# A change to a kernel

A Trainium2 kernel in Tile. Each change is traced through the code before it is run; then its result is given, and at the end why.

## The inputs

From the reference program:

~~~python
kernel_name = 'mk_macaron_d1_jaxref_r8_0da64a'
_drawn_inputs = setup_inputs
def setup_inputs(seed: int=0):
    np.random.seed(seed)
    _w = jnp.asarray
    def _L0_attn_setup():
        import jax, jax.numpy as jnp
        import numpy as np
        BATCH, SEQ, D_EMBED, N_HEADS, D_HEAD = (1, 256, 128, 16, 64)
        MASK_VAL = 10000000000.0
        key = jax.random.key(seed)
        ks = jax.random.split(key, 5)
        s = 1.0 / np.sqrt(D_EMBED).astype(np.float32)
        return {'x': jax.random.normal(ks[0], (BATCH, SEQ, D_EMBED), jnp.float32), 'W_Q': jax.random.normal(ks[1], (N_HEADS, D_HEAD, D_EMBED), jnp.float32) * s, 'W_K': jax.random.normal(ks[2], (N_HEADS, D_HEAD, D_EMBED), jnp.float32) * s, 'W_V': jax.random.normal(ks[3], (N_HEADS, D_HEAD, D_EMBED), jnp.float32) * s, 'W_O': jax.random.normal(ks[4], (N_HEADS, D_EMBED, D_HEAD), jnp.float32) * s}
    _L0_attn_in = _L0_attn_setup()
    def _L0_ffn_setup():
        import jax, jax.numpy as jnp
        import numpy as np
        NEG_INF = jnp.float32(-1000000000.0)
        def _router(x, Wr, br, top_k=2):
            logits = jnp.einsum('bsd,de->bse', x, Wr) + br
            _, top_idx = jax.lax.top_k(logits, top_k)
            num_experts = logits.shape[-1]
            mask = jnp.any(top_idx[..., None] == jnp.arange(num_experts), axis=-2)
            sparse_logits = jnp.where(mask, logits, NEG_INF)
            weights = jax.nn.softmax(sparse_logits, axis=-1)
            return (weights, top_idx, mask)
        key = jax.random.key(seed)
        ks = jax.random.split(key, 8)
        B, S, D, E, H = (4, 256, 128, 8, 512)
        sd = 1.0 / np.sqrt(D)
        sh = 1.0 / np.sqrt(H)
        x = jax.random.normal(ks[0], (B, S, D), dtype=jnp.float32)
        Wr = jax.random.normal(ks[1], (D, E), dtype=jnp.float32) * sd
        br = jnp.zeros((E,), dtype=jnp.float32)
        W1 = jax.random.normal(ks[2], (E, D, H), dtype=jnp.float32) * sd
        b1 = jnp.zeros((E, H), dtype=jnp.float32)
        W2 = jax.random.normal(ks[3], (E, H, D), dtype=jnp.float32) * sh
        b2 = jnp.zeros((E, D), dtype=jnp.float32)
        return {'x': x, 'Wr': Wr, 'br': br, 'W1': W1, 'b1': b1, 'W2': W2, 'b2': b2}
    _L0_ffn_in = _L0_ffn_setup()
    _d = {'L0_attn_x': _L0_attn_in['x'], 'L0_attn_W_Q': _L0_attn_in['W_Q'], 'L0_attn_W_K': _L0_attn_in['W_K'], 'L0_attn_W_V': _L0_attn_in['W_V'], 'L0_attn_W_O': _L0_attn_in['W_O'], 'L0_ffn_Wr': _L0_ffn_in['Wr'], 'L0_ffn_br': _L0_ffn_in['br'], 'L0_ffn_W1': _L0_ffn_in['W1'], 'L0_ffn_b1': _L0_ffn_in['b1'], 'L0_ffn_W2': _L0_ffn_in['W2'], 'L0_ffn_b2': _L0_ffn_in['b2']}
    _x0 = _d['L0_attn_x']
    _d['L0_attn_x'] = jax.random.normal(jax.random.fold_in(jax.random.key(seed), 1), (8, 512, 128), dtype=_x0.dtype)
    del _x0
    return _d
def setup_inputs(seed=0):
    import zlib
    import numpy as np
    out = dict(_drawn_inputs(seed))
    spreads = {'L0_ffn_br': (0.0, 0.1), 'L0_ffn_b1': (0.0, 0.1), 'L0_ffn_b2': (0.0, 0.1)}
    factors = {}
    for name, (base, spread) in spreads.items():
        noise = np.random.default_rng([zlib.crc32(name.encode()), seed]).standard_normal(out[name].shape)
        drawn = base * np.exp(spread * noise) if base else spread * noise
        out[name] = jnp.asarray(drawn.astype(out[name].dtype))
    for name, factor in factors.items():
        out[name] = (out[name] * factor).astype(out[name].dtype)
    return out
~~~

## The kernel

This version passes the check below. Parts that the changes do not touch are left out, as marked.

~~~python
from contextlib import ExitStack, contextmanager, nullcontext
import concourse.bass as bass
import concourse.tile as tile
from concourse import bass_isa, mybir
from concourse._compat import with_exitstack
F32 = mybir.dt.float32
F16 = mybir.dt.float16
BF = mybir.dt.bfloat16
I32 = mybir.dt.int32
AF = mybir.ActivationFunctionType
ALU = mybir.AluOpType
AX = mybir.AxisListType
PSUM = bass.MemoryType.PSUM
DRAM = bass.MemoryType.DRAM
NB, SEQ, D = 8, 512, 128
NH, DH = 16, 64
NE, HID = 8, 512
TS = SEQ // 128
WCOLS = 4 * HID
EPS = 1e-5
NEG = -1e9
PSC = 2.0 ** 14
LIFT = 14 * 0.6931471805599453
PAIRS = ((0, 0), (1, 0), (0, 1))
FIRST, LAST = 0, NB - 1
FFN1 = [[1, 2], [3, 4, 5, 6, 7]]
FFN2 = [[0, 1, 2], [3, 4], [5, 6]]
ROOM = {"a": [[1, 2], [0, 1, 2], [5, 6]], "b": [[3, 4, 5, 6, 7], [3, 4]]}
AHEAD = 4
def drain(steps):
    for _ in steps:
        pass
class Kernel:
    def __init__(self, ctx, tc, a):
        self.ctx, self.tc, self.nc, self.a = ctx, tc, tc.nc, a
        self.groups = self.turn = 0
        self.wdma = []
        self.pool_gate = None
        self.queued = {}
        self.pulse = []
    def pool(self, name, bufs, **kw):
        return self.ctx.enter_context(self.tc.tile_pool(name=name, bufs=bufs, **kw))
    def constants(self):
        nc = self.nc
        c = self.pool("const", 1)
        self.c = c
        self.lift = c.tile([128, 2], F32, name="lift")
        nc.vector.memset(self.lift[:, 0:1], 2.0 ** 3)
        nc.vector.memset(self.lift[:, 1:2], 2.0 ** 12)
        self.zero = c.tile([128, 2 * D], F16, name="zero")
        nc.vector.memset(self.zero, 0.0)
        maskf = c.tile([128, 128], F32, name="maskf")
# ... lines 53 to 57 left out
        self.mask = c.tile([128, 512], BF, name="mask")
        nc.vector.memset(self.mask, 0.0)
        nc.vector.tensor_copy(self.mask[:, 384:], maskf)
        low = c.tile([128, 128], F32, name="low")
# ... lines 62 to 66 left out
        self.lowb = c.tile([128, 128], BF, name="lowb")
        nc.vector.tensor_copy(self.lowb, low)
        self.onesb = c.tile([128, 128], BF, name="onesb")
        nc.vector.memset(self.onesb, 1.0)
        self.center = c.tile([128, 128], F32, name="center")
# ... lines 72 to 76 left out
        self.onesp = c.tile([1, 128], F32, name="onesp")
        nc.vector.memset(self.onesp, 1.0 / D)
        self.r8 = c.tile([128, NE], F32, name="r8")
        for e in range(NE):
            nc.vector.memset(self.r8[:, e : e + 1], float(NE - e))
        self.tri = c.tile([128, NE, NE], F32, name="tri")
        nc.vector.memset(self.tri, 0.0)
        self.tri128 = c.tile([128, NE, NE], F32, name="tri128")
# ... lines 85 to 89 left out
        ji = c.tile([24, 64], I32, name="ji")
        nc.gpsimd.iota(ji, pattern=[[1, 64]], base=0, channel_multiplier=0)
        self.jf = c.tile([24, 64], F32, name="jf")
        nc.vector.tensor_copy(self.jf, ji)
        pi = c.tile([24, 1], I32, name="pi")
        nc.gpsimd.iota(pi, pattern=[[0, 1]], base=0, channel_multiplier=1)
        self.later = c.tile([24, 2], F32, name="later")
# ... lines 97 to 101 left out
        self.pf = c.tile([24, 1], F32, name="pf")
        nc.vector.tensor_copy(self.pf, pi)
        nc.vector.tensor_scalar(pi, pi, NE - 2, None, ALU.bitwise_and)
        pe = c.tile([24, 1], F32, name="pe")
        nc.vector.tensor_copy(pe, pi)
        self.pair = c.tile([24, NE // 2], F32, name="pair")
# ... lines 108 to 111 left out
        self.one_hot = c.tile([3 * NE, NE], BF, name="one_hot")
        nc.vector.tensor_scalar(self.one_hot, self.jf[:, 0:NE], self.pf, None, ALU.is_equal)
        self.pick = c.tile([3 * NE, NE], BF, name="pick")
# ... lines 115 to 117 left out
    def warm_up(self):
        ps = self.mtile([128, 2 * D], "ps_0")
        for _ in range(20):
            self.nc.tensor.matmul(ps, lhsT=self.zero[:, 0:D], rhs=self.zero, start=True, stop=True)
    def pools(self):
        self.small = self.pool("small", 4)
        self.mid = self.pool("mid", 2)
        self.xp = self.pool("x", 5)
        self.rowp = self.pool("rows", 7)
        self.pm = self.pool("pm", 2, space=PSUM)
        self.psS = self.pool("psS", 2, space=PSUM)
        self.psH = self.pool("psH", 1, space=PSUM)
        self.psZ = self.pool("psZ", 1, space=PSUM)
        self.pyf = self.pool("pyf", 1, space=PSUM)
        self.routep = self.pool("routep", 1)
        self.top = self.pool("top", 1)
        self.bx = self.pool("bx", 2)
        self.bw = self.pool("bw", 5)
        self.bh = self.pool("bh", 4)
        self.by = self.pool("by", 2)
        self.gp = self.pool("gp", 3)
        self.dram = self.pool("dram", 1, space=DRAM)
        self.x = {}
        self.x2d = self.dram.tile([NB, 128, TS, D], F32, name="x2d")
        self.A = self.c.tile([128, 2, NH, D], F16, name="A")
        self.wv = self.c.tile([128, 2, NH * DH], F16, name="wvs")
        self.wo = self.c.tile([128, 2, 8, D], F16, name="wos")
        self.room = {
            k: self.dram.tile([max(8 * len(p) + NE - 1 for p in v) * 128, 2 * D], F16, name="xs" + k)
            for k, v in ROOM.items()
        }
    def mtile(self, shape, name):
        return self.pm.tile(shape, F32, name=name, tag="m")
    def rtile(self, shape, name):
        if self.wide:
            return self.mtile(shape, name)
        return self.htile(shape, name)
    def htile(self, shape, name):
        self.turn ^= 1
        return self.psH.tile(shape, F32, name=name, tag=f"h{self.turn}")
    def all_max(self, cols, name):
        ar = self.c.tile([128, cols.shape[1]], F32, name=name + "ar")
        self.nc.gpsimd.partition_all_reduce(ar, cols, 128, bass_isa.ReduceOp.max)
        return ar
    def powers(self, m, p, r):
        nc = self.nc
        nc.vector.tensor_scalar(m, m, 2.0 ** -100, None, ALU.max)
        nc.vector.tensor_scalar(
            p.bitcast(I32), m.bitcast(I32), 0x7F800000, None, ALU.bitwise_and
        )
        nc.vector.reciprocal(r, p)
    def split(self, hi, lo, w, scale):
        nc = self.nc
        nc.scalar.activation(hi, w, AF.Copy, scale=scale)
        nc.vector.scalar_tensor_tensor(lo, w, scale, hi, ALU.mult, ALU.subtract)
    def load_x(self, b, again=False):
        t = self.xp.tile([128, TS, D], F32, name="x")
        src = self.x2d[b] if again else self.a["x"][b].rearrange("(t p) d -> p t d", p=128)
        self.nc.sync.dma_start(out=t, in_=src)
        self.x[b] = t
    def load_weights(self, st):
        nc, a = self.nc, self.a
        w = {}
        w["wr"] = st.tile([128, NE], F32, name="wr")
        w["br"] = st.tile([1, NE], F32, name="br")
        w["b1"] = st.tile([3 * NE, HID], F32, name="b1")
        w["b2"] = st.tile([3 * NE, D], F32, name="b2")
        nc.sync.dma_start(out=w["wr"], in_=a["Wr"])
        nc.sync.dma_start(out=w["br"], in_=a["br"])
        nc.sync.dma_start(out=w["b1"], in_=a["b1"].unsqueeze(0).to_broadcast([3, NE, HID]))
        nc.sync.dma_start(out=w["b2"], in_=a["b2"].unsqueeze(0).to_broadcast([3, NE, D]))
        w["w1"] = [st.tile([128, 2, HID], F32, name=f"w1{g}", tag=f"w1{g}") for g in range(4)]
        w["w2"] = [st.tile([128, 2, 4, D], F32, name=f"w2{g}") for g in range(4)]
        self.load_pair(w, 0)
        return w
    def load_pair(self, w, g):
        nc, a, e = self.nc, self.a, slice(2 * g, 2 * g + 2)
        nc.sync.dma_start(out=w["w1"][g], in_=a["W1"][e].rearrange("e d h -> d e h"))
        nc.sync.dma_start(
            out=w["w2"][g], in_=a["W2"][e].rearrange("e (q p) d -> p e q d", p=128)
        )
    def load_more_weights(self, st, w):
        nc, a = self.nc, self.a
        w["wq"] = st.tile([DH, NH, D], F32, name="wq")
        w["wk"] = st.tile([DH, NH, D], F32, name="wk")
        nc.sync.dma_start(out=w["wq"], in_=a["WQ"].rearrange("a h e -> h a e"))
        nc.sync.dma_start(out=w["wk"], in_=a["WK"].rearrange("a h e -> h a e"))
    def load_last_weights(self, st, w):
        nc, a = self.nc, self.a
        w["wv"] = st.tile([128, NH * DH], F32, name="wv", tag="w10")
        w["wo"] = st.tile([128, 8, D], F32, name="wo", tag="w11")
        nc.sync.dma_start(out=w["wv"], in_=a["WV"])
        nc.sync.dma_start(out=w["wo"], in_=a["WO"].rearrange("(g p) e -> p g e", p=128))
    def maximum(self, out, src):
        self.nc.vector.tensor_reduce(out, src, AX.X, ALU.max, apply_absolute_value=True)
    def third(self, k, parts, w):
        nc = self.nc
        nc.scalar.copy(parts, w)
        if k < 2:
            nc.vector.scalar_tensor_tensor(
                w, parts, self.later[:, k : k + 1], w, ALU.mult, ALU.add
            )
    def bound(self, out, junk, w):
        return self.nc.scalar.activation(junk, w, AF.Abs, accum_out=out).ins
    def first_steps(self, st, w, ends):
        nc, c = self.nc, self.c
        self.wd = self.dram.tile([NE, 128, WCOLS], F16, name="wd")
        w["st"] = [st.tile([128, 2, WCOLS], F16, name=f"wst{g}") for g in range(4)]
        w["b1s"] = st.tile([3 * NE, HID], BF, name="b1s")
        w["b1m"] = st.tile([128, 1], F32, name="b1m")
        w["hot"] = [c.tile([3 * NE, 2], BF, name=f"hot{g}") for g in range(4)]
        self.b2 = c.tile([3 * NE, D], BF, name="b2s")
        self.u_y = c.tile([128, 4], F32, name="u_y")
        s_y = c.tile([128, 4], F32, name="s_y")
# ... lines 232 to 242 left out
        mx = st.tile([128, 2], F32, name="mxr")
# ... lines 244 to 248 left out
        p = c.tile([128, 1], F32, name="p_r")
        s = c.tile([128, 1], F32, name="s_r")
        self.powers(m[:, 0:1], p, s)
        nc.vector.tensor_scalar(s, s, 2.0 ** 5, None, ALU.mult)
        self.u_r = c.tile([128, 1], F32, name="u_r")
        nc.vector.tensor_scalar(self.u_r, p, 2.0 ** -7, None, ALU.mult)
        self.wr = c.tile([128, 2, NE], F16, name="wrs")
        self.split(self.wr[:, 0, :], self.wr[:, 1, :], ps, s)
    def pair_weights(self, st, w, g):
        nc, c, wst = self.nc, self.c, w["st"][g]
        mx = st.tile([128, 2], F32, name="mx", bufs=2)
# ... lines 260 to 275 left out
        p = c.tile([128, 2], F32, name=f"p_f{g}")
        s = c.tile([128, 2], F32, name=f"s_f{g}")
# ... lines 278 to 303 left out
    def pairs_done(self, w):
        nc, K = self.nc, 3 * NE
        v = self.c.tile([K, 4], F32, name="syv")
        nc.vector.tensor_tensor(v, self.pair, w["sy"][0:K, :], ALU.mult)
        self.s_y = self.c.tile([K, 1], F32, name="sye")
        nc.vector.tensor_reduce(self.s_y, v, AX.X, ALU.add)
        self.hot = self.c.tile([K, NE], BF, name="hot")
        nc.vector.tensor_scalar(self.hot, self.one_hot, self.s_y, None, ALU.mult)
    def attn_weights(self, st, w):
        nc, c = self.nc, self.c
        A = [st.tile([128, 8, D], F32, name="A32", tag=f"w1{2 + g}") for g in range(2)]
        mx = st.tile([128, 6], F32, name="mx2")
# ... lines 316 to 335 left out
        p = c.tile([128, 3], F32, name="p_a")
        r = c.tile([128, 3], F32, name="r_a")
        self.powers(ar[:, 0:3], p, r)
        self.rho = c.tile([128, 1], F32, name="rho")
        nc.vector.tensor_scalar(self.rho, p[:, 2:3], 2.0 ** -10, 1.0, ALU.mult, ALU.max)
        rr = c.tile([128, 1], F32, name="rr")
        nc.vector.reciprocal(rr, self.rho)
        s = c.tile([128, 3], F32, name="s_a")
# ... lines 344 to 346 left out
        self.u_a = c.tile([128, 1], F32, name="u_a")
        nc.vector.tensor_scalar(self.u_a, p[:, 2:3], 2.0 ** -8, rr, ALU.mult, ALU.mult)
        nc.vector.tensor_scalar(self.u_a, self.u_a, rr, None, ALU.mult)
        self.u_o = c.tile([128, 1], F32, name="u_o")
# ... lines 351 to 364 left out
    def stats(self, seqs, shift):
        nc, g = self.nc, self.nc.gpsimd
        n = TS * len(seqs)
        with self.tc.high_priority(offset=1500) if self.urgent else nullcontext():
            st = self.small.tile([128, n, 6], F32, name=f"bst{n}", bufs=3 if n == TS else 1)
            mv = self.small.tile([128, n, 2], F32, name=f"bmv{n}", bufs=3 if n == TS else 1)
            for i, b in enumerate(seqs):
                for t in range(TS):
                    nc.vector.bn_stats(st[:, TS * i + t, :], self.x[b][:, t, :])
            for t in range(n):
                nc.vector.bn_aggr(mv[:, t, :], st[:, t, :])
            v, r, t2 = (
                self.small.tile([128, n], F32, name=f"{k}{n}", bufs=3 if n == TS else 1)
                for k in ("lnv", "lnr", "lnt")
            )
            g = nc.vector if self.early else g
            g.tensor_scalar(v, mv[:, :, 1], EPS, None, ALU.add)
            g.tensor_scalar(
                r.bitcast(I32), v.bitcast(I32), -0.5, float(0x5F3759DF), ALU.mult, ALU.add
            )
            for _ in range(3):
                g.tensor_tensor(t2, r, r, ALU.mult)
                g.tensor_tensor(t2, t2, v, ALU.mult)
                g.tensor_scalar(t2, t2, -0.5, 1.5, ALU.mult, ALU.add)
                g.tensor_tensor(r, r, t2, ALU.mult)
            if shift:
                g.tensor_tensor(t2, v, r, ALU.mult)
                g.tensor_tensor(mv[:, :, 0], mv[:, :, 0], t2, ALU.subtract)
                g.tensor_scalar(r, r, 4.0, None, ALU.mult)
            else:
                g.tensor_tensor(r, r, self.rho.to_broadcast([128, n]), ALU.mult)
        return {
            b: (mv[:, TS * i : TS * i + TS, 0:1], r[:, TS * i : TS * i + TS])
            for i, b in enumerate(seqs)
        }
    def norm(self, b, st):
        nc, x, g = self.nc, self.x[b], self.nc.gpsimd
        mean, r = st[b]
        with self.tc.high_priority(offset=1500) if self.urgent else nullcontext():
            xn = self.mid.tile([128, TS, D], F32, name="xn")
            shape = [128, TS, D]
            if self.early:
                for t in range(TS):
# ... lines 408 to 410 left out
                    ).ins
            else:
                g.tensor_tensor(xn, x, mean.to_broadcast(shape), ALU.subtract)
                g.tensor_tensor(xn, xn, r.unsqueeze(2).to_broadcast(shape), ALU.mult)
        return xn
    def enter(self, piece, i, b, st=None):
        nc = self.nc
        xn = self.norm(b, st or self.stats([b], shift=True))
        rows = self.rowp.tile([128, TS, 2, D], F16, name="rows")
        piece["rows"].append(rows)
        nc.scalar.copy(rows[:, :, 0, :], xn)
        e = nc.vector if self.early else nc.gpsimd
        e.tensor_tensor(rows[:, :, 1, :], xn, rows[:, :, 0, :], ALU.subtract)
        xt = self.mid.tile([128, TS, 2, D], F16, name="xrt", bufs=3)
        self.last_enter = nc.sync.dma_start_transpose(
            xt.rearrange("p t l d -> p (t l) d"), rows.rearrange("p t l d -> p (t l d)")
        ).ins
        piece["xrt", i] = xt
    def logits(self, piece, i, b):
        nc, xt = self.nc, piece["xrt", i]
        ps = self.rtile([128, TS, NE], "ps_r")
        for t in range(TS):
            for k, (wl, xl) in enumerate(((0, 0), (1, 0), (0, 1))):
                nc.tensor.matmul(
                    ps[:, t, :], lhsT=xt[:, t, xl, :], rhs=self.wr[:, wl, :],
                    start=(k == 0), stop=(k == 2),
                )
        nc.vector.tensor_scalar(
            piece["logits"][:, TS * i : TS * i + TS, :], ps, self.u_r, None, ALU.mult
        )
    def open_piece(self, seqs, name):
        T = TS * len(seqs)
        nblk = 2 * T + NE - 1
        lp = self.routep
        piece = {
            "seqs": seqs, "T": T, "nblk": nblk, "rows": [], "name": name,
            "logits": lp.tile([128, T, NE], F32, name="lg" + name),
            "w": lp.tile([128, T, 2], F32, name="w" + name),
            "pos": lp.tile([128, T, 2], I32, name="pos" + name),
            "eid": lp.tile([1, nblk], I32, name="eid" + name),
            "sel": lp.tile([3 * NE, nblk], BF, name="sel" + name),
            "xs": self.room[next(k for k in ROOM if seqs in ROOM[k])][0 : nblk * 128, :],
            "ys": self.dram.tile([nblk * 128, D], F32, name="ys" + name),
        }
        piece["send"], piece["work"] = self.scatter(piece), self.blocks(piece)
        return piece
    def clear(self, k, first, last):
        r = self.room[k][first * 128 : last * 128, :].rearrange("(p r) c -> p r c", p=128)
        self.nc.sync.dma_start(
            out=r, in_=self.zero.unsqueeze(1).to_broadcast([128, last - first, 2 * D])
        )
    def behind(self, ins):
        return nullcontext() if ins is None else self.tc.issue_after(ins)
    def top_two(self, L, T):
        nc, tp = self.nc, self.top
        shape = [128, T, NE]
        r8 = self.r8.unsqueeze(1).to_broadcast(shape)
        m = [tp.tile([128, T], F32, name=f"tm{k}") for k in range(2)]
        oh = [tp.tile(shape, F32, name=f"oh{k}") for k in range(2)]
        v = tp.tile(shape, F32, name="tv")
        iv = tp.tile([128, T], F32, name="ti")
        src = L
        for k in range(2):
            nc.vector.tensor_reduce(m[k], src, AX.X, ALU.max)
            nc.vector.tensor_tensor(v, src, m[k].unsqueeze(2).to_broadcast(shape), ALU.is_equal)
            nc.vector.tensor_tensor(v, v, r8, ALU.mult)
            nc.vector.tensor_reduce(iv, v, AX.X, ALU.max)
            nc.vector.tensor_tensor(oh[k], r8, iv.unsqueeze(2).to_broadcast(shape), ALU.is_equal)
            if k == 0:
                src = tp.tile(shape, F32, name="tl2")
                nc.vector.scalar_tensor_tensor(src, oh[0], -3e38, L, ALU.mult, ALU.add)
        return m, oh, r8
    def shares(self, m, oh, T, out):
        nc, tp = self.nc, self.top
        mm = tp.tile([128, T], F32, name="mm")
        nc.vector.tensor_scalar(mm, m[0], NEG, None, ALU.max)
        ex = tp.tile([128, 3, T], F32, name="ex")
        nc.vector.tensor_tensor(ex[:, 0, :], m[0], mm, ALU.subtract)
# ... lines 489 to 491 left out
        den = tp.tile([128, T], F32, name="tden")
# ... lines 493 to 499 left out
        v = tp.tile([128, T, NE], F32, name="tv")
        u = tp.tile([128, T], F32, name="ti")
# ... lines 502 to 509 left out
    def dense(self, b, piece, weights, hot):
# ... lines 511 to 515 left out
        share = self.top.tile(shape, F32, name="share")
# ... lines 517 to 521 left out
        def first(n):
            e, q = divmod(n, 4)
            w = weights(e)
            pool, tag = ((self.psS, "s"), (self.psS, "s"), (self.psZ, "z"), (self.psH, "h0"))[n % 4]
            hps = pool.tile([128, 512], F32, name="hps", tag=tag)
            for k, (wl, xl) in enumerate(PAIRS):
                nc.tensor.matmul(
                    hps, lhsT=w[:, wl * 512 + q * 128 : wl * 512 + q * 128 + 128],
                    rhs=xt[:, :, xl, :], start=(k == 0), stop=(k == 2),
                )
            h = self.bh.tile([128, 2, 512], F16, name="h")
            a = nc.scalar.activation(h[:, 0, :], hps, AF.Relu)
            d = nc.vector.scalar_tensor_tensor(
                h[:, 1, :], hps, 0.0, h[:, 0, :], ALU.max, ALU.subtract
            )
            self.pulse.append((a.ins, d.ins))
            return h
        count = 4 * NE
        h = {n: first(n) for n in range(2)}
        for n in range(count):
# ... lines 542 to 545 left out
            if q == 0:
                pool, tag = ((self.pyf, "y"), (self.psH, "h1"))[e % 2]
                y = pool.tile([128, TS, D], F32, name="yps", tag=tag)
# ... lines 549 to 561 left out
            if q == 3:
                if e % 2 == 0:
                    wt = self.top.tile([128, TS, 2], F32, name="wt", bufs=2)
# ... lines 565 to 573 left out
                else:
                    yw = self.mid.tile([128, TS, D], F32, name="xn")
# ... lines 576 to 582 left out
    def in_order(self, *engines):
        traced = self.nc.cur_bb.bb.instructions
        last = traced[-1]
        yield
        assert traced is self.nc.cur_bb.bb.instructions
        start = next(k for k in reversed(range(len(traced))) if traced[k] is last) + 1
        for i in traced[start:]:
            if i.engine not in engines:
                continue
            before = self.queued.get(i.engine)
            if before is not None:
                self.tc.add_manual_dep(
                    i, before.name,
                    mybir.DependencyInfo(
                        mybir.DependencyClass.NoSync, mybir.DependencyReason.DATA
                    ),
                    reason="in_order",
                )
            self.queued[i.engine] = i
    def dispatch(self, piece):
        nc, tc = self.nc, self.tc
        T, nblk, L = piece["T"], piece["nblk"], piece["logits"]
# ... lines 605 to 607 left out
        M = tp.tile([128, T + 1, NE], BF, name="tM")
# ... lines 609 to 619 left out
        nb = tp.tile([128, NE], F32, name="nbk")
        nc.vector.tensor_scalar(nb, ps[:, T, :], 1.0 / 128, 63.5 / 128, ALU.mult, ALU.add)
        nc.vector.tensor_scalar(nb, nb, 2.0 ** 23, -(2.0 ** 23), ALU.add, ALU.add)
        tt = tp.tile([128, NE, NE], F32, name="ttri")
        wide = nb.unsqueeze(1).to_broadcast([128, NE, NE])
        nc.vector.tensor_tensor(tt, self.tri128, wide, ALU.mult)
        base = tp.tile([128, NE], F32, name="base")
        nc.vector.tensor_reduce(base, tt, AX.X, ALU.add)
        v = tp.tile(shape, F32, name="tv")
        R = tp.tile(shape, F32, name="tl2")
        nc.vector.tensor_tensor(R, ps[:, 0:T, :], base.unsqueeze(1).to_broadcast(shape), ALU.add)
        pf = tp.tile([128, T, 2], F32, name="pf")
# ... lines 632 to 635 left out
        ti = tp.tile([128, NE, NE], F32, name="ttri2")
        nc.vector.tensor_tensor(ti, self.tri, wide, ALU.mult)
        incl = tp.tile([128, NE], F32, name="incl")
        nc.vector.tensor_reduce(incl, ti, AX.X, ALU.add)
        K = 3 * NE
        ge = tp.tile([K, nblk, NE], BF, name="ge")
# ... lines 642 to 645 left out
        ef = tp.tile([K, nblk], F32, name="ef")
# ... lines 647 to 653 left out
    def scatter(self, piece):
        nc, tc, T = self.nc, self.tc, piece["T"]
        assert len(piece["rows"]) == len(piece["seqs"])
        yield from self.dispatch(piece)
        yield
        group = f"scatter{self.groups}"
        self.groups += 1
        for t in range(T):
            for k in range(2):
                ins = nc.gpsimd.indirect_dma_start(
                    out=piece["xs"][:, :],
                    out_offset=bass.IndirectOffsetOnAxis(ap=piece["pos"][:, t, k : k + 1], axis=0),
                    in_=piece["rows"][t // TS][:, t % TS].rearrange("p l d -> p (l d)"),
                    in_offset=None,
                )
                ins = ins.ins
                tc.declare_no_dep(ins, group=group, reason="the rows written are distinct")
                tc.add_to_no_dep_group(group, ins)
            yield
    def fetch(self, piece, j):
        nc, tc = self.nc, self.tc
        nblk = piece["nblk"]
        if j >= nblk:
            return
        if j % 4 == 0:
            n = min(4, nblk - j)
            xt = self.bx.tile([128, 2, 512], F16, name="xt")
# ... lines 681 to 690 left out
        wt = self.bw.tile([128, WCOLS], F16, name="wt")
# ... lines 692 to 696 left out
    def hidden(self, piece, j):
# ... lines 698 to 700 left out
        wt, xt, c = piece["wt", j], piece["xt", j // 4], j % 4 * 128
# ... lines 702 to 710 left out
        h = self.bh.tile([128, 2, 512], F16, name="h")
# ... lines 712 to 716 left out
    def blocks(self, piece):
        nc = self.nc
        nblk = piece["nblk"]
        drain(piece["send"])
        for j in range(AHEAD):
            self.fetch(piece, j)
        self.hidden(piece, 0)
        yield
        for j in range(nblk):
            self.fetch(piece, j + AHEAD)
            self.hidden(piece, j + 1)
            yield
            if j % 4 == 0:
                yps = self.pyf.tile([128, 4, D], F32, name="yps", tag="y")
            wt, h, y = piece.pop(("wt", j)), piece.pop(("h", j)), yps[:, j % 4, :]
            nc.tensor.matmul(
                y, lhsT=piece["sel"][:, j : j + 1].to_broadcast([3 * NE, 128]), rhs=self.b2,
                start=True, stop=False,
            )
            for k, (wl, hl) in enumerate(PAIRS):
                for q in range(4):
                    w = 1024 + wl * 512 + q * 128
                    nc.tensor.matmul(
                        y, lhsT=h[:, hl, q * 128 : q * 128 + 128], rhs=wt[:, w : w + 128],
                        start=False, stop=(k == 2 and q == 3),
                    )
            if j % 4 == 3 or j == nblk - 1:
                n, g = j % 4 + 1, j - j % 4
                yo = self.by.tile([128, 4, D], F32, name="yo")
                nc.scalar.copy(yo[:, 0:n, :], yps[:, 0:n, :])
                nc.sync.dma_start(
                    out=piece["ys"][g * 128 : (g + n) * 128, :].rearrange(
                        "(j p) d -> p j d", p=128
                    ),
                    in_=yo[:, 0:n, :],
                )
            yield
    def combine(self, piece, i, b, t):
        nc, x = self.nc, self.x[b]
        drain(piece["work"])
        g = self.gp.tile([128, 2, D], F32, name="g")
# ... lines 758 to 774 left out
    def finish(self, piece, i, b):
        with self.behind(self.wdma[-1]):
            self.load_x(b, again=True)
        for t in range(TS):
            with self.behind(self.pool_gate):
                self.combine(piece, i, b, t)
            yield
        self.nc.sync.dma_start(
            out=self.a["out"][b].rearrange("(t p) d -> p t d", p=128), in_=self.x[b]
        )
    def attn_pools(self):
        self.ap = self.pool("attn", 2)
        self.vp = self.pool("vp", 2)
        self.zp1 = self.pool("zp1", 1)
        self.yp = self.pool("yp", 4)
        self.pp = self.pool("pp", 3)
        self.hp = self.pool("hp", 2)
        self.tp = self.pool("tp", 3)
    def attn_in(self, b):
        nc = self.nc
        xn = self.norm(b, self.stats([b], shift=False))
        rows = self.mid.tile([128, 2, TS, D], F16, name="arow")
        nc.scalar.copy(rows[:, 0], xn)
        e = nc.vector if self.early else nc.gpsimd
        last = e.tensor_tensor(rows[:, 1], xn, rows[:, 0], ALU.subtract)
        xt = self.ap.tile([128, 2, SEQ], F16, name="axt")
        nc.sync.dma_start_transpose(
            xt.rearrange("p l (t d) -> p (l t) d", d=128), rows.rearrange("p l t d -> p (l t d)")
        )
        return {"b": b, "xt": xt, "last": last.ins}
    def values(self, s, half, t):
        nc, xt = self.nc, s["xt"]
        if t == 0:
            V = self.vp.tile([128, TS, 2, 8, DH + 1], F16, name="V")
            self.nc.vector.memset(V[:, :, 0, :, DH], 1.0)
            self.nc.vector.memset(V[:, :, 1, :, DH], 0.0)
            s["V", half] = V
        V = s["V", half]
        ps = self.mtile([128, 512], "ps_v")
        for k, (wl, xl) in enumerate(PAIRS):
            nc.tensor.matmul(
                ps, lhsT=xt[:, xl, t * 128 : t * 128 + 128],
                rhs=self.wv[:, wl, half * 512 : half * 512 + 512],
                start=(k == 0), stop=(k == 2),
            )
        ps = ps.rearrange("p (h d) -> p h d", d=DH)
        nc.scalar.copy(V[:, t, 0, :, 0:DH], ps)
        nc.vector.tensor_tensor(V[:, t, 1, :, 0:DH], ps, V[:, t, 0, :, 0:DH], ALU.subtract)
    def project(self, s, h):
        nc, xt = self.nc, s["xt"]
        ps = self.mtile([128, 512], "ps_y")
        for k, (al, xl) in enumerate(PAIRS):
            nc.tensor.matmul(
                ps, lhsT=self.A[:, al, h, :], rhs=xt[:, xl, :], start=(k == 0), stop=(k == 2)
            )
        y = self.yp.tile([128, 2, 512], F16, name="yT")
        self.split(y[:, 0, :], y[:, 1, :], ps, self.u_a)
        s["y", h] = y
    def scores(self, s, hp, n):
        nc, xt = self.nc, s["xt"]
        if n == 0:
            for h in (2 * hp, 2 * hp + 1):
                s["P", h] = self.pp.tile([128, 1280], F32, name="P32")
# ... lines 838 to 841 left out
        ps = self.psS.tile([128, 512], F32, name="ps_s", tag="s")
# ... lines 843 to 850 left out
        for hd, i, off in bank:
            w = 128 * (i + 1)
            o = 64 * i * (i + 1)
            P = s["P", 2 * hp + hd][:, o : o + w]
            nm = self.small.tile([128, 1], F32, name="nm", bufs=8)
# ... lines 856 to 862 left out
    def lifted(self, b, h):
        return h % 2 == 1
    def split_p(self, s, h):
        nc, P = self.nc, s["P", h]
        hl = self.hp.tile([128, 2, 1280], F16, name="Phl")
# ... lines 868 to 875 left out
        pt = self.tp.tile([128, 2, 10, 128], F16, name="PT")
# ... lines 877 to 880 left out
    def mix(self, s, h):
        nc = self.nc
        PT = s.pop(("PT", h))
        half, j = divmod(h, 8)
        V = s["V", half]
        zp = self.psZ.tile([128, TS, DH + 1], F32, name="zp", tag="z")
# ... lines 887 to 895 left out
        R = self.small.tile([128, TS], F32, name="R")
        nc.vector.reciprocal(R, zp[:, :, DH])
        if j % 2 == 0:
            s["zn"] = self.mid.tile([128, TS, 2, DH], F32, name="zn")
# ... lines 900 to 903 left out
        if j == 0:
            s["zt"] = self.zp1.tile([128, TS, 2, 512], F16, name="zt")
# ... lines 906 to 912 left out
        if j == 7:
            z = self.ap.tile([128, TS, 8, 128], F16, name="zT")
# ... lines 915 to 919 left out
            s["zT", half] = z
    def attn_out(self, s, i):
        nc, b = self.nc, s["b"]
        ps = self.mtile([128, D], "ps_o")
        n = 0
        for half in range(2):
            for c in range(4):
                for wl, zl in PAIRS:
                    nc.tensor.matmul(
                        ps, lhsT=s["zT", half][:, i, zl * 4 + c, :],
                        rhs=self.wo[:, wl, half * 4 + c, :],
                        start=(n == 0), stop=(n == 23),
                    )
                    n += 1
        x = self.x[b]
        nc.vector.scalar_tensor_tensor(
            x[:, i, :], ps, self.u_o, x[:, i, :], ALU.mult, ALU.add
        )
        if i == TS - 1:
            nc.sync.dma_start(out=self.x2d[b], in_=x)
    def run(self):
# ... lines 941 to 943 left out
        self.urgent = True
        self.constants()
        self.pools()
        p1 = [self.open_piece(s, f"a{i}") for i, s in enumerate(FFN1)]
        p2 = [self.open_piece(s, f"b{i}") for i, s in enumerate(FFN2)]
        where1 = {b: (p, i) for p in p1 for i, b in enumerate(p["seqs"])}
        where2 = {b: (p, i) for p in p2 for i, b in enumerate(p["seqs"])}
        where2[LAST] = None
        logits = self.routep.tile([128, TS, NE], F32, name="lg")
        ends = {"rows": [], "logits": logits}
        with self.tc.tile_pool(name="stage", bufs=1) as st:
            PE, ACT, DVE, POOL, SP = (
                e.engine for e in (nc.tensor, nc.scalar, nc.vector, nc.gpsimd, nc.sync)
            )
            with self.in_order(PE, ACT, DVE, SP):
# ... lines 959 to 968 left out
                for k in range(3):
                    self.third(k, self.b2, w["b2"])
                next(pairs[0])
                self.logits(ends, 0, FIRST)
            self.early = False
            def weights(e):
                return w["st"][e // 2][:, e % 2]
            def hot(e):
                return w["hot"][e // 2][:, e % 2 : e % 2 + 1]
            dense = self.dense(FIRST, ends, weights, hot)
            with self.in_order(DVE), self.tc.high_priority(offset=4000):
                next(pairs[0])
                next(pairs[0])
                next(dense)
                next(pairs[1])
                next(pairs[1])
            with self.tc.high_priority(offset=3000):
                attn = self.attn_weights(st, w)
                def route():
                    p = p1[0]
                    m = self.stats(p["seqs"], shift=True)
                    yield
                    yield
                    yield
                    for i, b in enumerate(p["seqs"]):
                        self.enter(p, i, b, m)
                        yield
                    yield
                    yield
                    for i, b in enumerate(p["seqs"]):
                        self.logits(p, i, b)
                    yield
                    yield from p["send"]
                routing = route()
                plan = {}
                def at(step, *when):
                    for n in when:
                        plan.setdefault(n, []).append(step)
                at(pairs[0], 0)
                at(pairs[1], 1, 2, 3, 4)
                at(pairs[2], 3, 5, 8, 9, 10, 11)
                at(pairs[3], 12, 14, 17, 18, 19, 20)
                at(routing, 2, 3, 4, 6, 8, 12, 13, 16, 24, 26, *range(27, 32))
                at(attn, 14, 15, 16, 17, 21, 22, 23, 25, 28, 29, 30)
                for n, _ in enumerate(dense):
                    a, d = self.pulse[max(0, n - 1)]
                    with self.behind(a), self.behind(d):
                        for g in plan.get(n, []):
                            next(g, None)
                    if n == 23:
                        self.pairs_done(w)
                        with self.behind(self.last_wd):
                            self.clear("a", 0, 31)
                drain(attn)
                drain(routing)
            with self.behind(self.last_wd):
                self.clear("b", 0, 47)
        self.attn_pools()
        self.early = True
        with self.in_order(PE, ACT, DVE):
            seqs = {0: self.attn_in(0)}
        self.pool_gate = None
        for t in range(TS):
            self.values(seqs[0], 0, t)
        for h in range(2):
            self.project(seqs[0], h)
        self.early = False
        self.wide = False
        N = NB * 8
        events, paced = [], []
        def at(t, f, *args):
            events.append((t, f, args))
        def pace(gen, units, t0, t1):
            paced.append([gen, units, t0, t1, 0])
        def tick(t):
            events.sort(key=lambda e: e[0])
            while events and events[0][0] <= t:
                _, f, args = events.pop(0)
                f(*args)
            for p in paced:
                gen, units, t0, t1, done = p
                want = min(units, int(units * (t - t0) / (t1 - t0) + 1e-6))
                while p[4] < want:
                    next(gen, None)
                    p[4] += 1
        def begin(b, t):
            if t == 0:
                load(b)
            self.early = b == 1
            with self.behind(self.pool_gate):
                self.combine(*where1[b], b, t)
            if t == TS - 1:
                seqs[b] = self.attn_in(b)
                self.pool_gate = None if self.early else seqs[b]["last"]
            self.early = False
        def enter(p, i, b):
            with self.behind(self.pool_gate):
                self.enter(p, i, b)
        def load(b):
            with self.behind(self.wdma[-1]):
                self.load_x(b)
        def ffn(p, t0, t1):
            pace(p["work"], 2 * p["nblk"] + 1, t0, t1)
        def send(p, t, t0, t1):
            at(t, next, p["send"])
            pace(p["send"], p["T"] + 1, t0, t1)
        def done(p, t0, t1):
            n = len(p["seqs"])
            for i, b in enumerate(p["seqs"]):
                pace(self.finish(p, i, b), TS + 1, t0 + (t1 - t0) * i / n, t0 + (t1 - t0) * (i + 1) / n)
        p = p1[1]
        means = {}
        def measure(seqs):
            for b in seqs:
                if b > 4:
                    self.load_x(b)
            means.update(self.stats(seqs, shift=True))
        self.urgent = False
        at(0.1, measure, p["seqs"][0:2])
        at(1.0, measure, p["seqs"][2:])
        for i, b in enumerate(p["seqs"]):
            at((0.3, 0.6, 1.4, 1.7, 2.0)[i], lambda i, b: self.enter(p1[1], i, b, means), i, b)
            at((0.8, 1.1, 1.9, 2.2, 2.5)[i], self.logits, p, i, b)
        at(2.6, next, p["send"])
        at(3.2, next, p["send"])
        pace(p["send"], p["T"], 6.2, 8)
        def urge(v):
            self.urgent = v
        at(2.5, urge, True)
        ffn(p1[0], 0.3, 5.0)
        ffn(p1[1], 7.0, 21)
        for b, t0, t1 in ((1, 5.2, 6.0), (2, 9.2, 10), (3, 21.2, 21.8), (4, 24, 25), (5, 29, 31), (6, 37, 39), (7, 45, 47)):
            for t in range(TS):
                at(t0 + (t1 - t0) * t / (TS - 1), begin, b, t)
        for b in range(1, NB):
            for t in range(TS):
                at(8 * b - 0.6 + 0.35 * t, lambda b, t: self.values(seqs[b], 0, t), b, t)
        for b in range(NB - 1):
            for t in range(TS):
                at(8 * b + 9.4 + 0.8 * t, lambda b, t: self.attn_out(seqs[b], t), b, t)
            at(8 * b + 12.2, lambda b: enter(*where2[b], b), b)
            at(8 * b + 14.2, lambda b: self.logits(*where2[b], b), b)
        send(p2[0], 30.5, 31.5, 33)
        ffn(p2[0], 32.5, 47)
        done(p2[0], 47.5, 53)
        send(p2[1], 46.5, 47.5, 48.5)
        ffn(p2[1], 48.5, 60)
        done(p2[1], 60.5, 63.5)
        send(p2[2], 62.5, 63.2, 64)
        ffn(p2[2], 64, 65)
        tick(0)
        for n in range(N + 1):
            b, hp = divmod(n, 8)
            s = seqs.get(b)
            b1, hp1 = divmod(n + 1, 8)
            b0, hp0 = divmod(n - 1, 8)
            ops = []
            if n < N:
                ops.append(lambda: self.scores(s, hp, 0))
                if n + 1 < N:
                    ops.append(lambda: self.project(seqs[b1], 2 * hp1))
                ops.append(lambda: self.scores(s, hp, 1))
            if 1 <= n <= N:
                ops.append(lambda: self.mix(seqs[b0], 2 * hp0))
            if n < N:
                ops.append(lambda: self.scores(s, hp, 2))
                ops.append(lambda: self.split_p(s, 2 * hp))
                if n + 1 < N:
                    ops.append(lambda: self.project(seqs[b1], 2 * hp1 + 1))
                ops.append(lambda: self.scores(s, hp, 3))
            if 1 <= n <= N:
                ops.append(lambda: self.mix(seqs[b0], 2 * hp0 + 1))
            if n < N:
                ops.append(lambda: self.scores(s, hp, 4))
                ops.append(lambda: self.split_p(s, 2 * hp + 1))
                if hp < 4:
                    ops.append(lambda: self.values(s, 1, hp))
            for m, op in enumerate(ops):
                op()
                tick(n + (m + 1) / len(ops))
        for i, b in enumerate(p2[2]["seqs"]):
            drain(self.finish(p2[2], i, b))
        for t in range(TS):
            self.attn_out(seqs[LAST], t)
        self.early = True
        ends["rows"].clear()
        self.enter(ends, 0, LAST)
        self.logits(ends, 0, LAST)
        wts = {}
        def fetched(e):
            if e not in wts:
                wts[e] = self.bw.tile([128, WCOLS], F16, name="wt")
                with self.behind(self.wdma[-1]):
                    nc.sync.dma_start(out=wts[e], in_=self.wd[e])
            return wts[e]
        for e in range(4):
            fetched(e)
        n = 0
        final = self.dense(LAST, ends, fetched, lambda e: self.hot[:, e : e + 1])
        next(final)
        for _ in final:
            n += 1
# ... lines 1171 to 1176 left out
def macaron(ctx: ExitStack, tc: tile.TileContext, a):
    Kernel(ctx, tc, a).run()
def kernel(**inputs):
# ... lines 1180 to 1198 left out
    a = {
        k: nc.dram_tensor(k, list(v.shape), mybir.dt.from_np(v.dtype), kind="ExternalInput").ap()
        for k, v in host.items()
    }
    a["out"] = nc.dram_tensor("out", [NB, SEQ, D], F32, kind="ExternalOutput").ap()
# ... lines 1204 to 1209 left out
~~~

## The check

Each version is built for the chip and then run in the instruction-level simulator with its race detector on. The run must end, and the outputs must be finite and agree with the reference within bounds. A version can fail by a data race, a semaphore race, a deadlock, NaN or inf, wrong values, a read of memory that it has not written, or a refusal by the build. The simulator fills memory that was never written with NaN and refuses most reads of bytes that still belong to an earlier tile. Tile gives a tile its slot at its first write; tiles of one tag take their slots in the order in which the code first writes them, while other ready work may be reordered; a deadlock over slots is found when the kernel is built. The race detector takes semaphore waits and drains, with what follows from them, as order. Queue order serves between TensorE's matmuls and transposes, except in the row-tile case below; on another engine it does not order a compute instruction's write after an earlier compute instruction's read, whatever the distance. It also counts as data races, when nothing orders them, two engines on one PSUM bank and 32-partition quadrant, reads included; two matmuls from different row tiles of one tiling mode into one bank and quadrant; and two Pool instructions in which different Q7 cores both read or both write the same 16 partitions, the cores being counted from each operand's start partition. A wait on an engine's compute instruction covers its earlier compute instructions. Most reads of SBUF or PSUM bytes last written under another tensor's name are refused, padding included.

## Change 1, to the kernel above

~~~diff
--- before.py
+++ after.py
@@ -23,9 +23,9 @@
 LIFT = 14 * 0.6931471805599453
 PAIRS = ((0, 0), (1, 0), (0, 1))
 FIRST, LAST = 0, NB - 1
-FFN1 = [[1, 2], [3, 4, 5, 6, 7]]
+FFN1 = [[1, 2], [3, 4], [5, 6, 7]]
 FFN2 = [[0, 1, 2], [3, 4], [5, 6]]
-ROOM = {"a": [[1, 2], [0, 1, 2], [5, 6]], "b": [[3, 4, 5, 6, 7], [3, 4]]}
+ROOM = {"a": ["a0", "a2", "b1"], "b": ["a1", "b0", "b2"]}
 AHEAD = 4
 def drain(steps):
     for _ in steps:
@@ -143,8 +143,7 @@
         self.wv = self.c.tile([128, 2, NH * DH], F16, name="wvs")
         self.wo = self.c.tile([128, 2, 8, D], F16, name="wos")
         self.room = {
-            k: self.dram.tile([max(8 * len(p) + NE - 1 for p in v) * 128, 2 * D], F16, name="xs" + k)
-            for k, v in ROOM.items()
+            k: self.dram.tile([(8 * 3 + NE - 1) * 128, 2 * D], F16, name="xs" + k) for k in ROOM
         }
     def mtile(self, shape, name):
         return self.pm.tile(shape, F32, name=name, tag="m")
@@ -449,7 +448,7 @@
             "pos": lp.tile([128, T, 2], I32, name="pos" + name),
             "eid": lp.tile([1, nblk], I32, name="eid" + name),
             "sel": lp.tile([3 * NE, nblk], BF, name="sel" + name),
-            "xs": self.room[next(k for k in ROOM if seqs in ROOM[k])][0 : nblk * 128, :],
+            "xs": self.room[next(k for k in ROOM if name in ROOM[k])][0 : nblk * 128, :],
             "ys": self.dram.tile([nblk * 128, D], F32, name="ys" + name),
         }
         piece["send"], piece["work"] = self.scatter(piece), self.blocks(piece)
@@ -1022,7 +1021,7 @@
                 drain(attn)
                 drain(routing)
             with self.behind(self.last_wd):
-                self.clear("b", 0, 47)
+                self.clear("b", 0, 31)
         self.attn_pools()
         self.early = True
         with self.in_order(PE, ACT, DVE):
@@ -1076,46 +1075,52 @@
             n = len(p["seqs"])
             for i, b in enumerate(p["seqs"]):
                 pace(self.finish(p, i, b), TS + 1, t0 + (t1 - t0) * i / n, t0 + (t1 - t0) * (i + 1) / n)
-        p = p1[1]
         means = {}
         def measure(seqs):
             for b in seqs:
                 if b > 4:
-                    self.load_x(b)
-            means.update(self.stats(seqs, shift=True))
-        self.urgent = False
-        at(0.1, measure, p["seqs"][0:2])
-        at(1.0, measure, p["seqs"][2:])
-        for i, b in enumerate(p["seqs"]):
-            at((0.3, 0.6, 1.4, 1.7, 2.0)[i], lambda i, b: self.enter(p1[1], i, b, means), i, b)
-            at((0.8, 1.1, 1.9, 2.2, 2.5)[i], self.logits, p, i, b)
-        at(2.6, next, p["send"])
-        at(3.2, next, p["send"])
-        pace(p["send"], p["T"], 6.2, 8)
-        def urge(v):
-            self.urgent = v
-        at(2.5, urge, True)
-        ffn(p1[0], 0.3, 5.0)
-        ffn(p1[1], 7.0, 21)
-        for b, t0, t1 in ((1, 5.2, 6.0), (2, 9.2, 10), (3, 21.2, 21.8), (4, 24, 25), (5, 29, 31), (6, 37, 39), (7, 45, 47)):
+                    load(b)
+            with self.behind(self.pool_gate):
+                means.update(self.stats(seqs, shift=True))
+        def admit(b):
+            p, i = where1[b]
+            with self.behind(self.pool_gate):
+                self.enter(p, i, b, means)
+        def first(p, start, step, t0, t1, t2):
+            at(start, measure, p["seqs"])
+            for i, b in enumerate(p["seqs"]):
+                at(start + 0.4 + step * i, admit, b)
+                at(start + 1.2 + step * i, self.logits, p, i, b)
+            at(t0, next, p["send"])
+            at(t0 + 0.5, next, p["send"])
+            pace(p["send"], p["T"], t1, t2)
+        def second(b, t, step):
+            for i in range(TS):
+                at(t + step * i, lambda i: self.attn_out(seqs[b], i), i)
+            if where2[b]:
+                at(t + 3.5 * step, lambda: enter(*where2[b], b))
+                at(t + 6 * step, lambda: self.logits(*where2[b], b))
+        first(p1[1], 0.1, 0.5, 2.6, 3.6, 5.0)
+        ffn(p1[0], 0.2, 4.8)
+        ffn(p1[1], 6.5, 15)
+        first(p1[2], 10.1, 0.6, 13.5, 14.5, 16)
+        ffn(p1[2], 17, 29)
+        for b, t0, t1 in ((1, 5.2, 6.0), (2, 9.2, 10), (3, 16.5, 18), (4, 25, 27), (5, 31, 32), (6, 37, 39), (7, 45, 47)):
             for t in range(TS):
                 at(t0 + (t1 - t0) * t / (TS - 1), begin, b, t)
         for b in range(1, NB):
             for t in range(TS):
                 at(8 * b - 0.6 + 0.35 * t, lambda b, t: self.values(seqs[b], 0, t), b, t)
         for b in range(NB - 1):
-            for t in range(TS):
-                at(8 * b + 9.4 + 0.8 * t, lambda b, t: self.attn_out(seqs[b], t), b, t)
-            at(8 * b + 12.2, lambda b: enter(*where2[b], b), b)
-            at(8 * b + 14.2, lambda b: self.logits(*where2[b], b), b)
+            second(b, 8 * b + 9.4, 0.8) if b < 6 else second(b, 8 * b + 9.0, 0.4)
         send(p2[0], 30.5, 31.5, 33)
         ffn(p2[0], 32.5, 47)
         done(p2[0], 47.5, 53)
         send(p2[1], 46.5, 47.5, 48.5)
         ffn(p2[1], 48.5, 60)
         done(p2[1], 60.5, 63.5)
-        send(p2[2], 62.5, 63.2, 64)
-        ffn(p2[2], 64, 65)
+        send(p2[2], 60, 60.5, 61.5)
+        ffn(p2[2], 61.5, 65)
         tick(0)
         for n in range(N + 1):
             b, hp = divmod(n, 8)
~~~

### Trace

Step 1, hunks in order.
- `FFN1` becomes three pieces, a0=[1,2], a1=[3,4], a2=[5,6,7]. `ROOM` now lists piece names.
- `self.room`: both DRAM rooms become (8*3+7)*128 = 31*128 rows; room b was 47 blocks.
- `open_piece`: the room is looked up by `name`.
- `clear("b", 0, 31)` replaces 47.
- Schedule: `admit`, `first` and `second` are new, and `measure` changes; `urge` and `self.urgent = False` go. Times move for ffn, begin, attn_out of sequence 6, and piece b2. Tags touched: `x` (5 slots), `rows` (7), `xrt` (3), `xn` (2), `bst8/12`, h0/h1, `axt` (2).

Step 2, rooms. T is 8, 8, 12 for a0..a2 and 12, 8, 8 for b0..b2, so `nblk = 2 * T + NE - 1` gives 23, 23, 31, 31, 23, 23. Room a holds a0, a2, b1 with a maximum of 31. Room b holds a1, b0, b2, also 31. The lookup `name in ROOM[k]` finds all six names. Could padding rows be read unwritten? `clear("a", 0, 31)` and `clear("b", 0, 31)` write every row of each room, so rows that a scatter skips hold zeros or an older piece's finite values under the same tensor name. `(p r) c` with p=128 divides 31*128 rows.

Step 3, room reuse in time. Room a: a0 is scattered in the stage and worked 0.2 to 4.8; a2 is scattered 14.5 to 16 and worked 17 to 29; b1 is scattered 47.5 to 48.5. Room b: a1 is scattered 3.6 to 5 and worked 6.5 to 15; b0 from 31.5 with work to 47; b2 from 60.5. Is a scatter ordered behind the earlier piece's fetches? `add_to_no_dep_group(group, ins)` uses a fresh `scatter{self.groups}` each time, so only scatters of one piece are exempt. The fetches are traced earlier on the same DRAM tile, and their read-then-write edge remains. Fetch's own lines are partly left out.

Step 4, generators. `scatter` asserts one row tile per sequence at its first `next`. a1: enters at 0.5 and 1.0, logits at 1.3 and 1.8, `next` at 2.6. a2: enters at 10.5, 11.1, 11.7; logits at 11.3, 11.9, 12.5; `next` at 13.5. b2: sequence 5 enters at 52.2; `second(6, 57.0, 0.4)` puts attn_out at 57.0 to 58.2, enter at 58.4, logits at 59.4; `next` at 60. Each assert holds. `drain(piece["send"])` in `blocks` covers any remainder.

Step 5, closures. `second` takes b as a parameter, so its lambdas bind per call; `first` has none and passes p, i and b to `at` as arguments. `where2[b]` exists for 0..6. Removing `p = p1[1]` leaves no reader of that p. `load` is a local defined above `measure`, and `self.wdma[-1]` already exists, since `begin` uses it the same way.

Step 6, attention of 6 at 57.0: is zT ready in the trace? At n=56, `divmod(55, 8)` is (6, 7). The list has twelve operations, and the second mix is index 8, traced before tick 56.75. So head 15 precedes attn_out at 57.0.

Step 7, `x` slots, the riskiest place. Five slots; the guard `if b > 4` means 0 to 4 came in earlier. At 10.1 the live tiles are x0 (until attn_out at 11.8), reloaded x1 (until 19.8) and reloaded x2 (until 27.8). Tiles x5, x6, x7 make six. Does x7 wait in a circle? It needs x0's release: `self.attn_out(seqs[b], i)` at 9.4 to 11.8 plus the x2d store. Those need zT of sequence 0 (traced before 9), `wo`, x0 and tag m. Tag m before 11.8 holds project and values tiles of sequence 1, fed by x1 and a0, not by x7. Slots come from a free pool, so x5 and x6 take the two free slots and x7 waits for a release that does not need it.

Step 8, what stalls behind x7? The statistics span all three sequences, so xn of enter(5) and `ps_r` of logits(5) stall. `ps_r` is an `htile`, and its tag may hold back hidden blocks of a1 (hidden's PSUM lines are left out). Attention of sequence 1 takes x1 and a0's output through tags s, z and m in the printed lines. The next xn after a2's three is enter(0) at 12.2, after attn_out(0). No printed cycle; a stall only.

Step 9, later x counts. At 16.5: x1, x2, x3. At 25: x2, x3, x4. At 31: x3, x4, x5. At 47.5: x5, x6, x7 plus finish tiles 0 and 1; finish(2) begins at 51.2, after finish(0) has ended. These fit.

Step 10, other tags. `rows`: a2's three plus b0's sequence 0 at 12.2 make four; later b0 holds three until 33. At most seven. `xrt`: at 12.2 tile 7 and tile 0 are waiting for logits, within three. `axt`: sequence 3 at 18 follows the last scores of 1 at n=15; sequence 4 at 27 follows 2 at n=23; sequence 5 at 32 follows 3 at n=31. `bmv8`: a0's enters are traced in the stage before a1's measure. `bmv12` is used once, until enter(7) at 11.7.

Step 11, data before combine. begin(3) at 16.5 follows a1's work end at 15; begin(5) at 31 follows a2's 29; begin(1) at 5.2 follows 4.8. `drain(piece["work"])` backs each. attn_in(3) at 18 precedes values at 23.4; attn_in(5) at 32 precedes 39.4.

Step 12, pool gate and urgency. At 0.1 the gate is None, and begin(1) leaves it None. At 10.1 it is attn_in(2)'s last Pool instruction, traced at 10.0, so `issue_after` points backward only. Leaving `urgent` True changes priority, and first-write order per tag stays as coded. No removed line carried a semaphore wait.

Step 13, space. lg, w and pos sum to the same bytes (T 20 = 8+12); eid grows 28 bytes and sel 14, plus padding for five more small tiles. `ge` alone shrinks from 47*8*2 = 752 to 496 bytes, so the total falls or stays near level. The instructions keep their engines and operand kinds.

Step 14, weighing. No certain fault was found. The riskiest new access is the load of x7 at 10.1 with six tiles wanting five slots; it closes by attn_out(0), which needs nothing from piece a2. The remaining doubt is a slot cycle through unseen lines of hidden or dispatch. The forecast is a pass.

Verdict before the run: it passes the check (chance of passing: 80 in 100).

### Result

The version deadlocked.

~~~text
DeadlockException: Deadlock detected!
Tile x_4955 (needed by I-4956, InstDMACopy from kernel.py::175) is waiting for a slot of tag 'x' (without tag= or offset=, a tile's tag is its name) of pool 'x' (bufs=5); all of that tag's slots are held by x_251, x_3530, x_4600, x_4951, x_4953.
Tile yps_6423 (needed by I-6424, InstMatmult from kernel.py::731) is waiting for a slot of tag 'y' of pool 'pyf' (bufs=1); all of that tag's slots are held by yps_5960.
Tile wt_5997 (needed by I-5998, InstDMACopy from kernel.py::691) is waiting for a slot of tag 'wt' (without tag= or offset=, a tile's tag is its name) of pool 'bw' (bufs=5); all of that tag's slots are held by wt_5378, wt_5494, wt_5653, wt_5795, wt_5895.
Tile V_11111 (needed by I-11112, InstMemset from kernel.py::808) is waiting for a slot of tag 'V' (without tag= or offset=, a tile's tag is its name) of pool 'vp' (bufs=2); all of that tag's slots are held by V_8977, V_9403.
If the tiles on a line above must be live at the same time, raise bufs= for their tag or give some of them another tag.
  line 1209, in kernel: with tile.TileContext(nc, schedule_with_timeline_sim=True) as tc:
~~~

## Trying a fix

The message's first line names the load of x7, `x_4955`, waiting at tag `x`. `x_4951` and `x_4953` fit x5 and x6, `x_251` x0, and `x_3530` and `x_4600` the reloaded x1 and x2. Steps 7 and 8 let x0 go after `attn_out`, but `enter(*where2[b], b)` at 12.2 still reads it in `norm`. Its `xn` comes in tag order after those of sequences 5, 6 and 7, whose shared `stats` needs x7, which needs x0's slot. `first(p1[2], 10.1, ...)` closed this circle; the `yps`, `wt` and `V` lines are likely work stalled behind it. A repair has to measure piece a2 when at most two x tiles are live. Between begin(1), ending at 6.0, and begin(2), at 9.2, only x0 and x1 are. An earlier start needs no sixth slot.

~~~diff
--- before.py
+++ after.py
@@ -1104,5 +1104,5 @@
         ffn(p1[0], 0.2, 4.8)
         ffn(p1[1], 6.5, 15)
-        first(p1[2], 10.1, 0.6, 13.5, 14.5, 16)
+        first(p1[2], 6.2, 0.6, 13.5, 14.5, 16)
         ffn(p1[2], 17, 29)
         for b, t0, t1 in ((1, 5.2, 6.0), (2, 9.2, 10), (3, 16.5, 18), (4, 25, 27), (5, 31, 32), (6, 37, 39), (7, 45, 47)):
~~~

At 6.2, x0, x1, x5, x6 and x7 make exactly five. The enters fall at 6.6, 7.2 and 7.8 and the logits at 7.4, 8.0 and 8.6, so x2 at 9.2 takes a slot whose readers are traced earlier. The `rows` tiles stay at four at 12.2, `xrt` within three, and no space is added. The new risk is the mixing of `ps_r` with the first hidden blocks of a1, or a second slot cycle later in the moved schedule; a pass is more likely. Chance of passing: 77 in 100.

The patched version passed the check.

The run confirms that the circle is gone and that no second fault shows; it was not run on a chip. The patch cures the fault. "A repair has to measure piece a2 when at most two x tiles are live" is too strong: splitting that piece's shared statistics would also break the circle, since `enter` of 5 could then free x5's slot for x7; that was not run. Given up is a2's late start: its `rows` wait from 6.6 for a scatter at 14.5. A start after 12.2, with later sends, is another place.

## Why change 1 failed

The rule that decides the case comes from the check: tiles of one tag are first written in code order, so an `xn` cannot pass an earlier one that is stalled. The other four holders were caught as well: x5 and x6 are last read by `enter` calls that need the shared statistics, and the `enter` calls that last read x1 and x2 write their `xn` later still. Before the change 5 to 7 were loaded at 1.0, before either reload and after `enter` of 3 and 4 at 0.3 and 0.6, whose `measure` covered only [3, 4]. Four tiles were then live in five slots.

On a chip. The build stops while the instructions are being ordered, so no program exists and nothing reaches a chip.

The trace in hindsight. Step 7 went wrong: "x0 (until attn_out at 11.8)" and "a release that does not need it". It took `attn_out` and the x2d store for x0's last accesses, though `second` traces a further reader of the same tile. The ends given for x1 and x2, 19.8 and 27.8, are short in the same way: 20.2 and 28.2.

Step 8 held both halves. It noted that the statistics span all three sequences and that "The next xn after a2's three is enter(0) at 12.2", then placed it "after attn_out(0)" without asking which tile that `xn` reads. Its "No printed cycle; a stall only" is therefore false.

Step 14 repeats the false closure. Step 7's count of six tiles for five slots was right, and Step 14's choice of the load of x7 as the riskiest access was too. The patched version moves that load to 6.2, where the count is five.

To carry over. When a load is moved so that more tiles of a tag are live than it has slots, follow each holder to its last reader in the code. Check whether that reader needs the waiting load, for instance through its other inputs or because its own output tile queues, in another tag, behind work that needs it.
